# A change to a kernel

A Trainium2 kernel in raw Bass. Each change is traced through the code before it is run; then its result is given, and at the end why.

## The inputs

From the reference program:

~~~python
kernel_name = 'mk_flamingo_gated_d1_seqx_r4_7771a1'
~~~

The reference program's inputs, by name, type and shape:

~~~text
x: float32 [4, 1024, 256]
ctx_1024: float32 [4, 154, 256]
g_xattn: float32 [1]
g_ffn: float32 [1]
L0_xattn_Wq: float32 [256, 256]
L0_xattn_bq: float32 [256]
L0_xattn_Wk: float32 [256, 256]
L0_xattn_bk: float32 [256]
L0_xattn_Wv: float32 [256, 256]
L0_xattn_bv: float32 [256]
L0_xattn_Wo: float32 [256, 256]
L0_xattn_bo: float32 [256]
L0_ffn_w_fc: float32 [1024, 256]
L0_ffn_b_fc: float32 [1024]
L0_ffn_w_proj: float32 [256, 1024]
L0_ffn_b_proj: float32 [256]
~~~

## The kernel

This version passes the check below. Parts that the changes do not touch are left out, as marked.

~~~python
from contextlib import ExitStack
import concourse.bass as bass
from concourse import mybir
ALU = mybir.AluOpType
ACT = mybir.ActivationFunctionType
AX = mybir.AxisListType
F32 = mybir.dt.float32
BF16 = mybir.dt.bfloat16
I16 = mybir.dt.int16
I32 = mybir.dt.int32
P = 128
EXPONENT = 0x7F800000
TINY = 2.0 ** -123
STEP = 2.0 ** -3
INVERSE = 254 << 7
PAIR = 2
MASKED = -1.0e11
EPS = 1e-5
def build(nc, x, ctx_in, g_xattn, g_ffn, Wq, bq, Wk, bk, Wv, bv, Wo, bo, w_fc, b_fc, w_proj, b_proj, out):
    B, S, D = x.shape
    CTX = ctx_in.shape[1]
    HID = w_fc.shape[0]
    BLK = 32
    HEADS, DH = 16, 16
    KC = D // P
    XB, HB = D // BLK, HID // BLK
    HC = HID // P
    T = S // P
    GT = 4
    NG = T // GT
    HALF = HID // 2
    HG = HEADS // 4
    VG = 4 * DH
    RB = -(-CTX // 32)
    ROWS = RB * 32
    R1 = CTX - P
    FIRST = S - CTX
    U = P - R1
    assert KC == 2 and NG == 2 and HC == 8 and HG == 4 and FIRST == (T - 2) * P + U
    UNITS = [(rb, list(range(HG))) for rb in range(RB - 1)] + [(RB - 1, [0, 1]), (RB - 1, [2, 3])]
    NU = len(UNITS)
    KEYS = [min(32 * (rb + 1), CTX) for rb, _ in UNITS]
    SCORES = [(rb, par) for rb in range(RB) for par in range(2)]
    NS = len(SCORES)
    BKEYS = [min(32 * (rb + 1), CTX) for rb in range(RB)]
    def prob_at(rb, hg):
        return HG * sum(BKEYS[:rb]) + hg * BKEYS[rb]
    with ExitStack() as stack:
        def sb(name, shape, dt=F32):
            return stack.enter_context(nc.sbuf_tensor(name, shape, dt))
        def ps(name, shape, dt=F32):
            return stack.enter_context(nc.psum_tensor(name, shape, dt))
        def sem(name):
            return stack.enter_context(nc.semaphore(name))
        ident_b = sb("ident_b", [P, P], BF16)
# ... lines 56 to 81 left out
        wfcT = sb("wfcT", [P, KC, HID], BF16)
# ... lines 83 to 115 left out
        xn = sb("xn", [P, GT, D])
        x_amax = sb("x_amax", [P, GT, XB])
        x_exp = sb("x_exp", [P, GT, XB])
        x_step, x_inv = sb("x_step", [P, GT, XB], BF16), sb("x_inv", [P, GT, XB], BF16)
        xq = sb("xq", [P, GT, D], BF16)
        xqi = sb("xqi", [P, GT, D], I16)
        xqT = sb("xqT", [P, GT, KC, P], BF16)
        h = sb("h", [P, 4, HID])
        h_amax = sb("h_amax", [P, 4, HB])
        h_exp = sb("h_exp", [P, 4, HB])
        h_step, h_inv = sb("h_step", [P, 4, HB], BF16), sb("h_inv", [P, 4, HB], BF16)
        hq = sb("hq", [P, 4, HID], BF16)
        hqi = sb("hqi", [P, 4, HID], I16)
        hqT = sb("hqT", [P, 2, HC, P], BF16)
        fc_ps = [ps(f"fc_ps{i}", [P, HALF]) for i in range(2)]
        hT_ps = ps("hT_ps", [P, HC, P], BF16)
        y_ps = ps("y_ps", [P, 512])
        xT_ps = ps("xT_ps", [P, HC, P], BF16)
# ... lines 134 to 148 left out
        w_amax_done, w_exp_done, w_step_done, w_rounded, wq_done, wT_tr, wT_sb = (
            sem(n) for n in ("w_amax_done", "w_exp_done", "w_step_done", "w_rounded", "wq_done", "wT_tr", "wT_sb"))
# ... lines 151 to 155 left out
        score_mm, max_done, probs_done, pT_tr, pT_sb, pv_mm, rden_done, mrden_done, outs_done, oT_mm, oT_sb = (
            sem(n) for n in ("score_mm", "max_done", "probs_done", "pT_tr", "pT_sb", "pv_mm", "rden_done",
                             "mrden_done", "outs_done", "oT_mm", "oT_sb"))
        resa_mm, resa_done = sem("resa_mm"), sem("resa_done")
        x1_done, bn_done, mv_done, rstd_step, rstd_done, xn_done = (
            sem(n) for n in ("x1_done", "bn_done", "mv_done", "rstd_step", "rstd_done", "xn_done"))
        x_amax_done, x_exp_done, x_step_done, x_rounded, xq_done, xT_tr, xT_sb = (
            sem(n) for n in ("x_amax_done", "x_exp_done", "x_step_done", "x_rounded", "xq_done", "xT_tr", "xT_sb"))
        fc_mm, gelu_done, h_amax_done, h_exp_done, h_step_done, h_rounded, hq_done, hT_tr, hT_sb, y_mm = (
            sem(n) for n in ("fc_mm", "gelu_done", "h_amax_done", "h_exp_done", "h_step_done", "h_rounded",
                             "hq_done", "hT_tr", "hT_sb", "y_mm"))
        y_free = sem("y_free")
        x_groups = x.rearrange("b (g n p) d -> (b g) p n d", p=P, g=NG)
        out_groups = out.rearrange("b (g n p) d -> (b g) p n d", p=P, g=NG)
        def group_of(view, b, g):
            return view[bass.ds(NG * b + g, 1), :, :, :].rearrange("o p n d -> (o p) n d")
        def batch_rows(view, b, first, n):
            return view[bass.ds(b, 1), first:first + n, :].rearrange("o s d -> (o s) d")
        block = stack.enter_context(nc.Block())
        @block.sync
        def _(sp):
            def load_attention(b):
                sp.wait_ge(rowsn_done, b)
                sp.wait_ge(ctxT_tr, b)
                sp.dma_start(rows0[:, :], batch_rows(x, b, FIRST, P)).then_inc(rows_in, 16)
                sp.dma_start(rows1[:, :], batch_rows(x, b, FIRST + P, R1)).then_inc(rows_in, 16)
                sp.dma_start(ctx0[:, :], batch_rows(ctx_in, b, 0, P)).then_inc(ctx_rows_in, 16)
                sp.dma_start(ctx1[:, :], batch_rows(ctx_in, b, P, R1)).then_inc(ctx_rows_in, 16)
            def load_x(b, g, later):
                if later:
                    sp.wait_ge(x1_done, NG * (b - 1) + g + 1)
                sp.dma_start(xin[:, g, :, :], group_of(x_groups, b, g)).then_inc(x_in[g], 16)
            def store(b, g):
                sp.wait_ge(y_free, 1 + T * b + GT * (g + 1))
                sp.dma_start(group_of(out_groups, b, g), result[:, g, :, :]).then_inc(stored[g], 16)
            sp.dma_start(rows0[:, :], batch_rows(x, 0, FIRST, P)).then_inc(rows_in, 16)
            sp.dma_start(rows1[:, :], batch_rows(x, 0, FIRST + P, R1)).then_inc(rows_in, 16)
            sp.dma_start(wk_sb[:, :, :], Wk.rearrange("(c p) n -> p c n", p=P)).then_inc(wk_in, 16)
            sp.dma_start(wq_sb[:, :, :], Wq.rearrange("(c p) n -> p c n", p=P)).then_inc(wq_in, 16)
            sp.dma_start(bv_rows[:, :], bv[None, :].broadcast_to([P, D])).then_inc(bv_in, 16)
            sp.dma_start(wv_sb[:, :, :], Wv.rearrange("(c p) n -> p c n", p=P)).then_inc(wv_in, 16)
            sp.dma_start(bo_rows[:, :], bo[None, :].broadcast_to([P, D])).then_inc(bo_in, 16)
            sp.dma_start(wproj_raw[:, :, :], w_proj.rearrange("(c p) k -> p c k", p=P)).then_inc(wproj_in, 16)
            sp.wait_ge(bias_zeroed, 1)
            sp.dma_start(bias_row[0:65:32, 0:HID], b_fc[None, :].broadcast_to([3, HID])).then_inc(bias_in, 16)
            sp.dma_start(bias_row[0:65:32, HID:HID + D], b_proj[None, :].broadcast_to([3, D])).then_inc(bias_in, 16)
            sp.dma_start(wo_sb[:, :, :], Wo.rearrange("(c p) n -> p c n", p=P)).then_inc(wo_in, 16)
            load_x(0, 0, False)
            load_x(0, 1, False)
            load_attention(1)
            with sp.Fori(0, B - 2) as b:
                for g in range(NG):
                    load_x(b + 1, g, True)
                store(b, 0)
                load_attention(b + 2)
                store(b, 1)
            for g in range(NG):
                load_x(B - 1, g, True)
            for b in (B - 2, B - 1):
                for g in range(NG):
                    store(b, g)
            for g in range(NG):
                sp.wait_ge(stored[g], 16 * B + 16)
        @block.gpsimd
        def _(pool):
            nc.gpsimd.memset(a_mv[:, :, :], 0.0).then_inc(a_mv_zeroed, 1)
            for a in (ident_f, ident_b, first_causal):
# ... lines 223 to 289 left out
        def _(pe):
            mm, tr = nc.tensor.matmul, nc.tensor.transpose
            def turn_ctx(b):
                pe.wait_ge(ctx_rows_in, 32 * b + 32)
                if isinstance(b, int) and b == 0:
                    pe.wait_ge(const_done, 2)
                for c in range(KC):
                    tr(att_c[:, c * CTX:c * CTX + P], ctx0[:, c * P:(c + 1) * P], ident_f[:, :])
                    i = tr(att_c[:, c * CTX + P:(c + 1) * CTX], ctx1[:, c * P:(c + 1) * P], ident_f[0:R1, 0:R1])
                i.then_inc(ctxT_tr, 1)
            def turn_rows(b):
                pe.wait_ge(rowsn_done, b + 1)
                for c in range(KC):
                    tr(att_b[:, c * ROWS:c * ROWS + P], rowsn0[:, c * P:(c + 1) * P], ident_f[:, :])
                    i = tr(att_b[:, c * ROWS + P:c * ROWS + CTX], rowsn1[:, c * P:(c + 1) * P], ident_f[0:R1, 0:R1])
                i.then_inc(rowsT_tr, 1)
            def project_k(b):
                pe.wait_ge(ctxT_sb, b + 1)
                if isinstance(b, int) and b == 0:
                    pe.wait_ge(wk_in, 16)
                else:
                    pe.wait_ge(resa_done, b)
                for c in range(KC):
                    for k in range(KC):
                        i = mm(att_a[:, c * CTX:(c + 1) * CTX], wk_sb[:, k, c * P:(c + 1) * P], ctxT[:, k, :],
                               start=(k == 0), stop=(k == KC - 1))
                i.then_inc(k_mm, 1)
            def project_q(b):
                if isinstance(b, int) and b == 0:
                    pe.wait_ge(wq_in, 16)
                pe.wait_ge(rowsT_sb, b + 1)
                for c in range(KC):
                    for k in range(KC):
                        i = mm(att_b[:, c * ROWS:(c + 1) * ROWS], wq_sb[:, k, c * P:(c + 1) * P], rowsT[:, k, :],
                               start=(k == 0), stop=(k == KC - 1))
                i.then_inc(q_mm, 1)
            def project_v(b):
                if isinstance(b, int) and b == 0:
                    pe.wait_ge(wv_in, 16)
                pe.wait_ge(kT_sb, b + 1)
                for k in range(KC):
                    mm(att_a[:, 0:D], ctxT[:, k, 0:P], wv_sb[:, k, :], start=(k == 0), stop=(k == KC - 1))
                for k in range(KC):
                    i = mm(att_a[0:R1, D:2 * D], ctxT[:, k, P:CTX], wv_sb[:, k, :], start=(k == 0),
                           stop=(k == KC - 1))
                i.then_inc(v_mm, 1)
            def mean_values(b):
                pe.wait_ge(qT_sb, b + 1)
                pe.wait_ge(v_sb, b + 1)
                for hg in range(HG):
                    mean = att_b[64 * (hg % 2):64 * (hg % 2) + 64, hg // 2:hg // 2 + 1]
                    mm(mean, v0[:, hg, 0:VG], inv_ctx[:, :], start=True, stop=False)
                    i = mm(mean, v1[:, hg, 0:VG], inv_ctx[0:R1, :], start=False, stop=True)
                i.then_inc(mean_mm, 1)
            def project_mean(b):
                if isinstance(b, int) and b == 0:
                    pe.wait_ge(wo_in, 16)
                pe.wait_ge(mean_sb, b + 1)
                for c in range(KC):
                    i = mm(att_a[:, 0:D], attT[:, c, 0:P], wo_sb[:, c, :], start=(c == 0), stop=(c == KC - 1))
                i.then_inc(resm_mm, 1)
            def scores(b, s):
                rb, par = SCORES[s]
                n, keys, bank = NS * b + s, BKEYS[rb], score_ps[s % 3]
                if s == 0:
                    if isinstance(b, int) and b == 0:
                        pe.wait_ge(masks_done, 1)
                    pe.wait_ge(resm_done, b + 1)
                if s == 1:
                    pe.wait_ge(mean_sb, b + 1)
                if s >= 3:
                    pe.wait_ge(probs_done, n - 2)
                part = slice(64 * par, 64 * par + 64)
                w = keys - 32 * rb
                for i in range(2):
                    mm(bank[:, i * keys:(i + 1) * keys], qdiag[part, i, rb, :, :], kT[part, i, 0:keys],
                       start=True, stop=False)
                    last = mm(bank[:, i * keys + 32 * rb:(i + 1) * keys], ident_b[:, :], causal[:, 0:w],
                              start=False, stop=True)
                last.then_inc(score_mm, 1)
            def turn_probs(b, u):
                rb, gs = UNITS[u]
                n, keys = NU * b + u, KEYS[u]
                if u == 0:
                    pe.wait_ge(probs_done, NS * b + NS)
                else:
                    pe.wait_ge(pT_sb, n)
                for i, hg in enumerate(gs):
                    at = prob_at(rb, hg)
                    turn = mm if i == 0 and keys == 64 else tr
                    last = turn(att_a[0:min(keys, P), i * P:(i + 1) * P], probs[:, at:at + min(keys, P)],
                                ident_f[:, :])
                    if keys > P:
                        last = tr(att_a[0:keys - P, (2 + i) * P:(3 + i) * P], probs[:, at + P:at + keys],
                                  ident_f[:, :])
                last.then_inc(pT_tr, 1)
            def weigh_values(b, u):
                rb, gs = UNITS[u]
                n, keys = NU * b + u, KEYS[u]
                pe.wait_ge(pT_sb, n + 1)
                for i, hg in enumerate(gs):
                    k = min(keys, P)
                    last = mm(att_b[:, i * (VG + 1):(i + 1) * (VG + 1)], probsT[0:k, i, :], v0[0:k, hg, :],
                              start=True, stop=(keys <= P))
                    if keys > P:
                        last = mm(att_b[:, i * (VG + 1):(i + 1) * (VG + 1)], probsT[0:keys - P, 2 + i, :],
                                  v1[:, hg, :], start=False, stop=True)
                last.then_inc(pv_mm, 1)
            def turn_outs(b, u):
                rb, gs = UNITS[u]
                pe.wait_ge(outs_done, NU * b + u + 1)
                if u >= 1:
                    pe.wait_ge(oT_sb, NU * b + u)
                for i, hg in enumerate(gs):
                    part = slice(64 * (hg % 2), 64 * (hg % 2) + 64)
                    last = mm(att_c[part, 32 * (hg // 2):32 * (hg // 2) + 32], outs[:, i, :, :], fold[:, :],
                              start=True, stop=True)
                last.then_inc(oT_mm, 1)
            def project_attention(b):
                pe.wait_ge(oT_sb, NU * b + NU)
                for t in range(2):
                    first = R1 + P * t
                    for c in range(KC):
                        last = mm(att_a[:, t * D:(t + 1) * D], attT[:, c, first:first + P], wo_sb[:, c, :],
                                  start=(c == 0), stop=(c == KC - 1))
                last.then_inc(resa_mm, 1)
            def turn_x(b, g):
                if isinstance(b, int) and b == 0 and g == 0:
                    pe.wait_ge(wT_sb, 2)
                pe.wait_ge(xq_done, NG * b + g + 1)
                for t in range(GT):
                    for c in range(KC):
                        last = tr(xT_ps[:, KC * t + c, :], xq[:, t, c * P:(c + 1) * P], ident_b[:, :])
                last.then_inc(xT_tr, 1)
            def fc(b, t, first):
                n = T * b + t
                if first and t == 0:
                    pe.wait_ge(wT_sb, 4)
                    pe.wait_ge(bias3_done, 3)
                if t % GT == 0:
                    pe.wait_ge(xT_sb, NG * b + t // GT + 1)
                for s in range(2):
                    if not (first and t == 0):
                        pe.wait_ge(gelu_done, 2 * n - 1 + s)
                    cols = slice(s * HALF, (s + 1) * HALF)
                    mm(fc_ps[s][:, :], ones_b[:, :], bias3[:, cols], start=True, stop=False)
                    for c in range(KC):
                        last = mm(fc_ps[s][:, :], xqT[:, t % GT, c, :], wfcT[:, c, cols], start=False,
                                  stop=(c == KC - 1))
                    last.then_inc(fc_mm, 1)
            def turn_h(b, t):
                pe.wait_ge(hq_done, T * b + t + 1)
                for c in range(HC):
                    last = tr(hT_ps[:, c, :], hq[:, t % 4, c * P:(c + 1) * P], ident_b[:, :])
                last.then_inc(hT_tr, 1)
            def proj(b, t):
                n = T * b + t
                pe.wait_ge(y_free, n + 1)
                mm(y_ps[:, 0:D], ones_b[:, :], bias3[:, HID:HID + D], start=True, stop=False)
                pe.wait_ge(hT_sb, n + 1)
                for c in range(HC):
                    last = mm(y_ps[:, 0:D], hqT[:, t % 2, c, :], wprojT[:, c, :], start=False, stop=(c == HC - 1))
                last.then_inc(y_mm, 1)
            def body(b):
                fc(b, 2, False); project_attention(b); fc(b, 3, False); turn_h(b, 0); turn_ctx(b + 1)
                proj(b, 0); turn_rows(b + 1); project_k(b + 1); turn_h(b, 1); project_q(b + 1)
                project_v(b + 1); proj(b, 1); turn_x(b, 1); mean_values(b + 1); fc(b, 4, False)
                project_mean(b + 1); turn_h(b, 2); fc(b, 5, False); proj(b, 2); turn_h(b, 3)
                scores(b + 1, 0); fc(b, 6, False); scores(b + 1, 1); scores(b + 1, 2); proj(b, 3)
                scores(b + 1, 3); scores(b + 1, 4); scores(b + 1, 5); turn_h(b, 4); scores(b + 1, 6)
                scores(b + 1, 7); scores(b + 1, 8); scores(b + 1, 9); fc(b, 7, False); turn_probs(b + 1, 0)
                weigh_values(b + 1, 0); proj(b, 4); turn_probs(b + 1, 1); turn_outs(b + 1, 0)
                weigh_values(b + 1, 1); turn_probs(b + 1, 2); turn_h(b, 5); turn_outs(b + 1, 1)
                weigh_values(b + 1, 2); proj(b, 5); turn_h(b, 6); turn_probs(b + 1, 3); turn_x(b + 1, 0)
                turn_outs(b + 1, 2); weigh_values(b + 1, 3); turn_probs(b + 1, 4); fc(b + 1, 0, False)
                turn_outs(b + 1, 3); weigh_values(b + 1, 4); proj(b, 6); turn_probs(b + 1, 5)
                fc(b + 1, 1, False); turn_h(b, 7); turn_outs(b + 1, 4); weigh_values(b + 1, 5); proj(b, 7)
                turn_outs(b + 1, 5)
            def last_body(b):
                project_attention(b); turn_h(b, 0); fc(b, 2, False); proj(b, 0); turn_h(b, 1)
                fc(b, 3, False); turn_x(b, 1); proj(b, 1); fc(b, 4, False); fc(b, 5, False); turn_h(b, 2)
                fc(b, 6, False); proj(b, 2); turn_h(b, 3); fc(b, 7, False); proj(b, 3); turn_h(b, 4)
                proj(b, 4); turn_h(b, 5); proj(b, 5); turn_h(b, 6); proj(b, 6); turn_h(b, 7); proj(b, 7)
            def turn_weight(k):
                pe.wait_ge(wq_done, k // 2 + 1)
                for c in range(HC):
                    last = tr(w_ps[k][:, c, :], (hq[:, c // 4, (c % 4) * D + k * P:(c % 4) * D + (k + 1) * P] if k < 2
                                                 else hq[:, k, c * P:(c + 1) * P]), ident_b[:, :])
                last.then_inc(wT_tr, 1)
            turn_ctx(0); project_k(0); turn_rows(0); project_q(0); project_v(0); mean_values(0)
            project_mean(0); scores(0, 0); scores(0, 1); scores(0, 2); scores(0, 3); turn_weight(0)
            scores(0, 4); scores(0, 5); scores(0, 6); turn_weight(1); scores(0, 7); scores(0, 8)
            scores(0, 9); turn_probs(0, 0); weigh_values(0, 0); turn_probs(0, 1); turn_weight(2)
            turn_outs(0, 0); weigh_values(0, 1); turn_x(0, 0); turn_probs(0, 2); turn_outs(0, 1)
            turn_weight(3); weigh_values(0, 2); turn_probs(0, 3); fc(0, 0, True); turn_outs(0, 2)
            weigh_values(0, 3); turn_probs(0, 4); turn_outs(0, 3); weigh_values(0, 4); turn_probs(0, 5)
            fc(0, 1, True); turn_outs(0, 4); weigh_values(0, 5); turn_outs(0, 5)
            with pe.Fori(0, B - 1) as b:
                body(b)
            last_body(B - 1)
        @block.scalar
        def _(act):
            run = nc.scalar.activation
            def norm_rows(b):
                act.wait_ge(rows_in, 32 * b + 32)
                act.wait_ge(a_rstd_done, b + 1)
                run(rowsn0[:, :], rows0[:, :], ACT.Identity, bias=a_shift[:, 0:1], scale=a_rstd[:, 0:1])
                run(rowsn1[:, :], rows1[:, :], ACT.Identity, bias=a_shift[0:R1, 1:2], scale=a_rstd[0:R1, 1:2])\
                    .then_inc(rowsn_done, 1)
            def copy_ctxT(b):
                act.wait_ge(ctxT_tr, b + 1)
                run(ctxT[:, :, :], att_c[:, 0:KC * CTX], ACT.Copy).then_inc(ctxT_sb, 1)
            def copy_kT(b):
                if isinstance(b, int) and b == 0:
                    act.wait_ge(bkq_in, 32)
                act.wait_ge(k_mm, b + 1)
                for c in range(KC):
                    last = run(kT[:, c, :], att_a[:, c * CTX:(c + 1) * CTX], ACT.Identity, bias=bk_sb[:, c:c + 1])
                last.then_inc(kT_sb, 1)
            def copy_rowsT(b):
                if isinstance(b, int) and b == 0:
                    act.wait_ge(zeroed, 12)
                act.wait_ge(rowsT_tr, b + 1)
                run(rowsT[:, :, 0:CTX], att_b[:, 0:KC * ROWS].rearrange("p (c r) -> p c r", c=KC)[:, :, 0:CTX],
                    ACT.Copy).then_inc(rowsT_sb, 1)
            def spread_q(b):
                if isinstance(b, int) and b == 0:
                    act.wait_ge(masks_done, 2)
                act.wait_ge(q_mm, b + 1)
                for c in range(KC):
                    for j in range(4):
                        last = run(qdiag[:, c, :, j, :], att_b[:, c * ROWS:(c + 1) * ROWS].rearrange(
                            "p (n r) -> p n r", r=32), ACT.Identity, bias=bq_spread[:, c, j:j + 1],
                            scale=query_mask[:, j:j + 1])
                last.then_inc(qT_sb, 1)
            def spread_mean(b):
                act.wait_ge(mean_mm, b + 1)
                run(attT[:, :, 0:P], att_b[:, 0:KC, None].broadcast_to([P, KC, P]), ACT.Copy).then_inc(mean_sb, 1)
            def exp_scores(b, s):
                rb, par = SCORES[s]
                keys = BKEYS[rb]
                act.wait_ge(max_done, NS * b + s + 1)
                for i in range(2):
                    at = prob_at(rb, 2 * i + par)
                    last = run(probs[:, at:at + keys], score_ps[s % 3][:, i * keys:(i + 1) * keys], ACT.Exp,
                               bias=neg_max[:, rb, par, i:i + 1])
                last.then_inc(probs_done, 1)
            def copy_probsT(b, u):
                gs, keys = UNITS[u][1], KEYS[u]
                act.wait_ge(pT_tr, NU * b + u + 1)
                w, k = len(gs) * P, min(keys, P)
                last = run(probsT[0:k, 0:len(gs), :], att_a[0:k, 0:w], ACT.Copy)
                if keys > P:
                    last = run(probsT[0:keys - P, 2:4, :], att_a[0:keys - P, 2 * P:4 * P], ACT.Copy)
                last.then_inc(pT_sb, 1)
            def norm_x(b, g):
                act.wait_ge(rstd_done, NG * b + g + 1)
                for t in range(GT):
                    last = run(xn[:, t, :].rearrange("p (n w k) -> p n k w", w=BLK, k=PAIR),
                               xt[:, g, t, :].rearrange("p (n k w) -> p n k w", w=BLK, k=PAIR), ACT.Identity,
                               bias=shift[:, t:t + 1], scale=rstd[:, t:t + 1])
                last.then_inc(xn_done, 1)
            def copy_xT(b, g):
                act.wait_ge(xT_tr, NG * b + g + 1)
                run(xqT[:, :, :, :], xT_ps[:, :, :], ACT.Copy).then_inc(xT_sb, 1)
            def gelu(b, t):
                n = T * b + t
                for s in range(2):
                    act.wait_ge(fc_mm, 2 * n + s + 1)
                    run(h[:, t % 4, s * HALF:(s + 1) * HALF], fc_ps[s][:, :], ACT.Gelu).then_inc(gelu_done, 1)
            def copy_hT(b, t):
                act.wait_ge(hT_tr, T * b + t + 1)
                run(hqT[:, t % 2, :, :], hT_ps[:, :, :], ACT.Copy).then_inc(hT_sb, 1)
            def body(b):
                gelu(b, 2); copy_hT(b, 0); copy_ctxT(b + 1); gelu(b, 3); norm_rows(b + 1); norm_x(b, 1)
                copy_rowsT(b + 1); copy_hT(b, 1); copy_kT(b + 1); spread_q(b + 1); copy_xT(b, 1)
                spread_mean(b + 1); gelu(b, 4); copy_hT(b, 2); gelu(b, 5); copy_hT(b, 3); gelu(b, 6)
                exp_scores(b + 1, 0); exp_scores(b + 1, 1); exp_scores(b + 1, 2); exp_scores(b + 1, 3)
                exp_scores(b + 1, 4); exp_scores(b + 1, 5); exp_scores(b + 1, 6); exp_scores(b + 1, 7)
                copy_hT(b, 4); exp_scores(b + 1, 8); exp_scores(b + 1, 9); copy_probsT(b + 1, 0)
                norm_x(b + 1, 0); copy_probsT(b + 1, 1); copy_probsT(b + 1, 2); copy_hT(b, 5); gelu(b, 7)
                copy_probsT(b + 1, 3); copy_xT(b + 1, 0); copy_hT(b, 6); copy_probsT(b + 1, 4)
                gelu(b + 1, 0); copy_probsT(b + 1, 5); copy_hT(b, 7); gelu(b + 1, 1)
            def last_body(b):
                gelu(b, 2); copy_hT(b, 0); norm_x(b, 1); gelu(b, 3); copy_hT(b, 1); copy_xT(b, 1)
                gelu(b, 4); gelu(b, 5); copy_hT(b, 2); gelu(b, 6); copy_hT(b, 3); gelu(b, 7); copy_hT(b, 4)
                copy_hT(b, 5); copy_hT(b, 6); copy_hT(b, 7)
            act.dma_start(ctx0[:, :], batch_rows(ctx_in, 0, 0, P)).then_inc(ctx_rows_in, 16)
            act.dma_start(ctx1[:, :], batch_rows(ctx_in, 0, P, R1)).then_inc(ctx_rows_in, 16)
            as_cols = "(c p) -> p c"
            for a, source in ((bk_sb, bk), (bq_sb, bq)):
                act.dma_start(a[:, :], source.rearrange(as_cols, p=P), allow_slow_non_contiguous=True)\
                    .then_inc(bkq_in, 16)
            act.dma_start(wfc_raw[:, :, :], w_fc.rearrange("(c p) d -> p c d", p=P)).then_inc(wfc_in, 16)
            def first_bias_part():
                act.wait_ge(bias_in, 32)
                run(bias3[:, 0:HID].rearrange("a (n w k) -> a n k w", w=BLK, k=PAIR),
                    bias_row[:, 0:HID].rearrange("a (n k w) -> a n k w", w=BLK, k=PAIR), ACT.Copy)
                run(bias3[:, HID:HID + D], bias_row[:, HID:HID + D], ACT.Copy).then_inc(bias3_done, 1)
            def second_bias_part():
                act.wait_ge(bias_split, 1)
                run(bias3[32:33, :], bias_rest[32:33, :], ACT.Copy).then_inc(bias3_done, 1)
            def tanh_gates():
                act.wait_ge(gates_in, 32)
                run(tanh_g[:, :], gates[:, :], ACT.Tanh).then_inc(tanh_done, 1)
            def copy_weight(k):
                act.wait_ge(wT_tr, k + 1)
                if k < 2:
                    run(wfcT[:, k, :].rearrange("p (n w k) -> p n k w", w=BLK, k=PAIR),
                        w_ps[k].rearrange("p c (n k w) -> p (c n) k w", w=BLK, k=PAIR), ACT.Copy).then_inc(wT_sb, 1)
                else:
                    run(wprojT[:, :, (k - 2) * P:(k - 1) * P], w_ps[k], ACT.Copy).then_inc(wT_sb, 1)
            copy_ctxT(0); norm_rows(0); copy_kT(0); copy_rowsT(0); spread_q(0); tanh_gates(); spread_mean(0)
            exp_scores(0, 0); first_bias_part(); exp_scores(0, 1); exp_scores(0, 2); copy_weight(0)
            exp_scores(0, 3); norm_x(0, 0); exp_scores(0, 4); exp_scores(0, 5); exp_scores(0, 6)
            exp_scores(0, 7); exp_scores(0, 8); exp_scores(0, 9); second_bias_part(); copy_probsT(0, 0)
            copy_probsT(0, 1); copy_weight(1); copy_weight(2); copy_probsT(0, 2); copy_xT(0, 0)
            copy_weight(3); copy_probsT(0, 3); gelu(0, 0); copy_probsT(0, 4); copy_probsT(0, 5); gelu(0, 1)
            with act.Fori(0, B - 1) as b:
                body(b)
            last_body(B - 1)
        @block.vector
        def _(dve):
            tt, ts, red = nc.vector.tensor_tensor, nc.vector.tensor_scalar, nc.vector.tensor_reduce
            def paired(a):
                return a.rearrange("p t (n w k) -> p (t n) w k", w=BLK, k=PAIR)
            def over_block(magic):
                pairs = magic.rearrange("p t (n o k) -> p (t n) o k", o=1, k=PAIR)
                return pairs.broadcast_to([P, pairs.shape[1], BLK, PAIR])
# ... lines 619 to 633 left out
            def mean_residual(b, later):
# ... lines 635 to 637 left out
                if later:
                    dve.wait_ge(x1_done, NG * b)
                nc.vector.scalar_tensor_tensor(out=res_mean[:, :], in0=att_a[:, 0:D], scalar=tanh_g[:, 0:1],
                                               in1=gated_bo[:, :], op0=ALU.mult, op1=ALU.add).then_inc(resm_done, 1)
            def max_scores(b, s):
                rb, par = SCORES[s]
                keys = BKEYS[rb]
                dve.wait_ge(score_mm, NS * b + s + 1)
                red(neg_max[:, rb, par, :], score_ps[s % 3][:, 0:2 * keys].rearrange("p (g k) -> p g k", k=keys),
                    AX.X, ALU.max, negate=True).then_inc(max_done, 1)
            def weigh_outs(b, u):
                gs = len(UNITS[u][1])
# ... lines 650 to 667 left out
            def att_residual(b):
                dve.wait_ge(x1_done, NG * b + 2)
                dve.wait_ge(resa_mm, b + 1)
                nc.vector.scalar_tensor_tensor(out=xt[:, 1, 2:4, :], in0=att_a[:, :].rearrange("p (t d) -> p t d", t=2),
# ... lines 672 to 684 left out
            def quant_x_max(b, g):
                n = NG * b + g
                dve.wait_ge(xn_done, n + 1)
                red(x_amax[:, :, :].rearrange("p t (n k) -> p (t n) k", k=PAIR),
                    xn[:, :, :].rearrange("p t (n w k) -> p (t n) k w", w=BLK, k=PAIR), AX.X, ALU.max,
                    apply_absolute_value=True).then_inc(x_amax_done, 1)
            def quant_x_exp(b, g):
                n = NG * b + g
                dve.wait_ge(x_amax_done, n + 1)
                ts(x_exp[:, :, :].bitcast(I32), x_amax[:, :, :].bitcast(I32), EXPONENT, None, ALU.bitwise_and)\
                    .then_inc(x_exp_done, 1)
            def quant_x_step(b, g):
                n = NG * b + g
                dve.wait_ge(x_exp_done, n + 1)
                ts(x_step[:, :, :], x_exp[:, :, :], TINY, STEP, ALU.max, ALU.mult).then_inc(x_step_done, 1)
                dve.wait_ge(x_step_done, 2 * n + 1)
                ts(x_inv[:, :, :].bitcast(I16), x_step[:, :, :].bitcast(I16), -1, INVERSE, ALU.mult, ALU.add)\
                    .then_inc(x_step_done, 1)
            def quant_x_round(b, g):
                n = NG * b + g
                dve.wait_ge(x_step_done, 2 * n + 2)
                tt(paired(xqi[:, :, :]), paired(xn[:, :, :]), over_block(x_inv[:, :, :]), ALU.mult).then_inc(x_rounded, 1)
            def quant_x_scale(b, g):
                n = NG * b + g
                dve.wait_ge(x_rounded, n + 1)
                tt(paired(xq[:, :, :]), paired(xqi[:, :, :]), over_block(x_step[:, :, :]), ALU.mult)\
                    .then_inc(xq_done, 1)
            def quant_h_max(b, t):
                n = T * b + t
                dve.wait_ge(gelu_done, 2 * n + 2)
                red(h_amax[:, t % 4, :].rearrange("p (n k) -> p n k", k=PAIR),
                    h[:, t % 4, :].rearrange("p (n w k) -> p n k w", w=BLK, k=PAIR), AX.X, ALU.max,
                    apply_absolute_value=True).then_inc(h_amax_done, 1)
            def quant_h_exp(b, t):
                n = T * b + t
                dve.wait_ge(h_amax_done, n + 1)
                ts(h_exp[:, t % 4, :].bitcast(I32), h_amax[:, t % 4, :].bitcast(I32), EXPONENT, None, ALU.bitwise_and)\
                    .then_inc(h_exp_done, 1)
            def quant_h_step(b, t):
                n = T * b + t
                dve.wait_ge(h_exp_done, n + 1)
                ts(h_step[:, t % 4, :], h_exp[:, t % 4, :], TINY, STEP, ALU.max, ALU.mult)\
                    .then_inc(h_step_done, 1)
                dve.wait_ge(h_step_done, 2 * n + 1)
                ts(h_inv[:, t % 4, :].bitcast(I16), h_step[:, t % 4, :].bitcast(I16), -1, INVERSE, ALU.mult, ALU.add)\
                    .then_inc(h_step_done, 1)
            def quant_h_round(b, t):
                n = T * b + t
                dve.wait_ge(h_step_done, 2 * n + 2)
                tt(paired(hqi[:, t % 4:t % 4 + 1, :]), paired(h[:, t % 4:t % 4 + 1, :]),
                   over_block(h_inv[:, t % 4:t % 4 + 1, :]), ALU.mult).then_inc(h_rounded, 1)
            def quant_h_scale(b, t):
                n = T * b + t
                dve.wait_ge(h_rounded, n + 1)
                tt(paired(hq[:, t % 4:t % 4 + 1, :]), paired(hqi[:, t % 4:t % 4 + 1, :]),
                   over_block(h_step[:, t % 4:t % 4 + 1, :]), ALU.mult).then_inc(hq_done, 1)
            def add_y(b, t):
                g = t // GT
                if t % GT == 0:
                    dve.wait_ge(stored[g], 16 * b + 16)
                dve.wait_ge(y_mm, T * b + t + 1)
                nc.vector.scalar_tensor_tensor(out=result[:, g, t % GT, :], in0=y_ps[:, 0:D], scalar=tanh_g[:, 1:2],
                                               in1=xt[:, g, t % GT, :], op0=ALU.mult, op1=ALU.add)\
                    .then_inc(y_free, 1)
# ... lines 749 to 770 left out
            def last_body(b):
                quant_h_max(b, 1); quant_h_exp(b, 1); att_residual(b); quant_h_step(b, 1); stats_x(b, 1)
                quant_h_round(b, 1); quant_h_max(b, 2); quant_h_scale(b, 1); add_y(b, 0); quant_x_max(b, 1)
                quant_h_exp(b, 2); quant_x_exp(b, 1); quant_x_step(b, 1); quant_x_round(b, 1)
                quant_h_step(b, 2); quant_x_scale(b, 1); quant_h_max(b, 3); quant_h_round(b, 2)
                quant_h_exp(b, 3); add_y(b, 1); quant_h_step(b, 3); quant_h_scale(b, 2)
                quant_h_round(b, 3); quant_h_max(b, 4); quant_h_scale(b, 3); quant_h_exp(b, 4)
                quant_h_max(b, 5); quant_h_step(b, 4); quant_h_exp(b, 5); quant_h_round(b, 4)
                quant_h_max(b, 6); quant_h_scale(b, 4); add_y(b, 2); quant_h_step(b, 5)
                quant_h_exp(b, 6); quant_h_max(b, 7); quant_h_round(b, 5); add_y(b, 3); quant_h_step(b, 6)
                quant_h_exp(b, 7); quant_h_scale(b, 5); quant_h_round(b, 6); quant_h_step(b, 7)
                add_y(b, 4); quant_h_scale(b, 6); quant_h_round(b, 7); add_y(b, 5); quant_h_scale(b, 7)
                add_y(b, 6); add_y(b, 7)
            def quant_w_max(i):
                dve.wait_ge(*((wfc_in, 16), (wproj_in, 16))[i])
                red(w_amax[:, i, :], w_raw[i].rearrange("p c (k w) -> p (c k) w", w=BLK), AX.X, ALU.max,
                    apply_absolute_value=True).then_inc(w_amax_done, 1)
            def quant_w_exp(i):
                dve.wait_ge(w_amax_done, i + 1)
                ts(w_exp[:, i, :].bitcast(I32), w_amax[:, i, :].bitcast(I32), EXPONENT, None, ALU.bitwise_and)\
                    .then_inc(w_exp_done, 1)
# ... lines 792 to 797 left out
            def quant_w_round(i):
                dve.wait_ge(w_step_done, 2 * i + 2)
                tt(wqi[:, i, :].rearrange("p (n w k) -> p n k w", w=BLK, k=PAIR),
                   w_raw[i].rearrange("p c (n k w) -> p (c n) k w", w=BLK, k=PAIR),
                   w_inv[:, i, :].rearrange("p (n k o) -> p n k o", k=PAIR, o=1)
                   .broadcast_to([P, HC * XB // PAIR, PAIR, BLK]), ALU.mult).then_inc(w_rounded, 1)
            def quant_w_scale(i):
                dve.wait_ge(w_rounded, i + 1)
                tt(paired(hq[:, 2 * i:2 * i + 2, :]), paired(wqi[:, i:i + 1, :]),
                   over_block(w_step[:, i:i + 1, :]), ALU.mult).then_inc(wq_done, 1)
            w_raw = (wfc_raw[:, :, :], wproj_raw[:, :, :])
            nc.vector.memset(bias_row[:, :], 0.0).then_inc(bias_zeroed, 1)
            dve.sem_inc(y_free, 1)
            for g in range(NG):
                dve.sem_inc(stored[g], 16)
            nc.vector.memset(head_mask[:, :], 0.0).then_inc(mask_step, 1)
            dve.wait_ge(a_mv_zeroed, 1)
            def make_masks():
                dve.wait_ge(mask_step, 1)
                dve.wait_ge(const_done, 5)
# ... lines 818 to 825 left out
            def spread_bq():
                dve.wait_ge(bkq_in, 32)
                dve.wait_ge(masks_done, 1)
                tt(bq_spread[:, :, :], bq_sb[:, :, None].broadcast_to([P, KC, 4]),
                   query_mask[:, None, :].broadcast_to([P, KC, 4]), ALU.mult).then_inc(masks_done, 1)
# ... lines 831 to 837 left out
            def second_bias_part():
                dve.wait_ge(bias_split, 1)
                nc.vector.tensor_copy(bias3[64:65, :], bias_rest[64:65, :]).then_inc(bias_split, 1)
            def second_bias_rest():
                dve.wait_ge(bias_split, 2)
                tt(bias_rest[64:65, :], bias_rest[64:65, :], bias3[64:65, :], ALU.subtract).then_inc(bias_split, 1)
            def third_bias_part():
                dve.wait_ge(bias_split, 3)
                nc.vector.tensor_copy(bias3[64:65, :], bias_rest[64:65, :]).then_inc(bias3_done, 1)
            def gate_bo():
                dve.wait_ge(tanh_done, 1)
                dve.wait_ge(bo_in, 16)
                ts(gated_bo[:, :], bo_rows[:, :], tanh_g[:, 0:1], None, ALU.mult).then_inc(gbo_done, 1)
# ... lines 851 to 864 left out
_INS = ["x", "ctx_1024", "g_xattn", "g_ffn", "L0_xattn_Wq", "L0_xattn_bq", "L0_xattn_Wk", "L0_xattn_bk",
        "L0_xattn_Wv", "L0_xattn_bv", "L0_xattn_Wo", "L0_xattn_bo", "L0_ffn_w_fc", "L0_ffn_b_fc",
        "L0_ffn_w_proj", "L0_ffn_b_proj"]
def kernel(**inputs):
# ... lines 869 to 873 left out
    for name in _INS:
        a = np.ascontiguousarray(inputs[name])
        arrays[f"in_{name}"] = a
        args.append(nc.dram_tensor(f"in_{name}", a.shape, mybir.dt.from_np(a.dtype), kind="ExternalInput").ap())
    x = inputs["x"]
    args.append(nc.dram_tensor("out_0", x.shape, mybir.dt.from_np(x.dtype), kind="ExternalOutput").ap())
# ... lines 880 to 882 left out
~~~

## The check

Each version is built for the chip and then run in the instruction-level simulator with its race detector on. The run must end, and the outputs must be finite and agree with the reference within bounds. A version can fail by a data race, a semaphore race, a deadlock, NaN or inf, wrong values, a read of memory that it has not written, or a refusal by the build. The simulator fills memory that was never written with NaN and refuses most reads of bytes that still belong to an earlier tile. The race detector takes semaphore waits and drains, with what follows from them, as order. Queue order serves between TensorE's matmuls and transposes, except in the row-tile case below; on another engine it does not order a compute instruction's write after an earlier compute instruction's read, whatever the distance. It also counts as data races, when nothing orders them, two engines on one PSUM bank and 32-partition quadrant, reads included; two matmuls from different row tiles of one tiling mode into one bank and quadrant; and two Pool instructions in which different Q7 cores both read or both write the same 16 partitions, the cores being counted from each operand's start partition. A wait on an engine's compute instruction covers its earlier compute instructions. Most reads of SBUF or PSUM bytes last written under another tensor's name are refused, padding included.

## Change 1, to the kernel above

~~~diff
--- before.py
+++ after.py
@@ -119,7 +119,7 @@
         x_step, x_inv = sb("x_step", [P, GT, XB], BF16), sb("x_inv", [P, GT, XB], BF16)
         xq = sb("xq", [P, GT, D], BF16)
         xqi = sb("xqi", [P, GT, D], I16)
-        xqT = sb("xqT", [P, GT, KC, P], BF16)
+        xqT = sb("xqT", [P, NG, GT * KC, P], BF16)
         h = sb("h", [P, 4, HID])
         h_amax = sb("h_amax", [P, 4, HB])
         h_exp = sb("h_exp", [P, 4, HB])
@@ -159,11 +159,13 @@
         resa_mm, resa_done = sem("resa_mm"), sem("resa_done")
         x1_done, bn_done, mv_done, rstd_step, rstd_done, xn_done = (
             sem(n) for n in ("x1_done", "bn_done", "mv_done", "rstd_step", "rstd_done", "xn_done"))
-        x_amax_done, x_exp_done, x_step_done, x_rounded, xq_done, xT_tr, xT_sb = (
-            sem(n) for n in ("x_amax_done", "x_exp_done", "x_step_done", "x_rounded", "xq_done", "xT_tr", "xT_sb"))
-        fc_mm, gelu_done, h_amax_done, h_exp_done, h_step_done, h_rounded, hq_done, hT_tr, hT_sb, y_mm = (
+        x_amax_done, x_exp_done, x_step_done, x_rounded, xq_done = (
+            sem(n) for n in ("x_amax_done", "x_exp_done", "x_step_done", "x_rounded", "xq_done"))
+        xT_sb = [sem(f"xT_sb{g}") for g in range(NG)]
+        hT_sb = [sem(f"hT_sb{i}") for i in range(2)]
+        fc_mm, gelu_done, h_amax_done, h_exp_done, h_step_done, h_rounded, hq_done, y_mm = (
             sem(n) for n in ("fc_mm", "gelu_done", "h_amax_done", "h_exp_done", "h_step_done", "h_rounded",
-                             "hq_done", "hT_tr", "hT_sb", "y_mm"))
+                             "hq_done", "y_mm"))
         y_free = sem("y_free")
         x_groups = x.rearrange("b (g n p) d -> (b g) p n d", p=P, g=NG)
         out_groups = out.rearrange("b (g n p) d -> (b g) p n d", p=P, g=NG)
@@ -185,6 +187,17 @@
                 if later:
                     sp.wait_ge(x1_done, NG * (b - 1) + g + 1)
                 sp.dma_start(xin[:, g, :, :], group_of(x_groups, b, g)).then_inc(x_in[g], 16)
+            def turn_x(b, g):
+                sp.wait_ge(xq_done, NG * b + g + 1)
+                if b >= 1:
+                    sp.wait_ge(fc_mm, 2 * (T * (b - 1) + GT * (g + 1)))
+                sp.dma_start_transpose(xqT[:, g, :, :], xq[:, :, :].rearrange("p t d -> p (t d)")).then_inc(xT_sb[g], 16)
+            def turn_h(b, t):
+                n = T * b + t
+                sp.wait_ge(hq_done, n + 1)
+                if n >= 2:
+                    sp.wait_ge(y_mm, n - 1)
+                sp.dma_start_transpose(hqT[:, t % 2, :, :], hq[:, t % 4, :]).then_inc(hT_sb[t % 2], 16)
             def store(b, g):
                 sp.wait_ge(y_free, 1 + T * b + GT * (g + 1))
                 sp.dma_start(group_of(out_groups, b, g), result[:, g, :, :]).then_inc(stored[g], 16)
@@ -203,17 +216,30 @@
             load_x(0, 0, False)
             load_x(0, 1, False)
             load_attention(1)
-            with sp.Fori(0, B - 2) as b:
-                for g in range(NG):
-                    load_x(b + 1, g, True)
+            turn_x(0, 0)
+            turn_h(0, 0)
+            for b in range(B):
+                more = b + 1 < B
+                if more:
+                    load_x(b + 1, 0, True)
+                turn_h(b, 1)
+                turn_x(b, 1)
+                if more:
+                    load_x(b + 1, 1, True)
+                turn_h(b, 2)
+                turn_h(b, 3)
+                if b + 2 < B:
+                    load_attention(b + 2)
+                turn_h(b, 4)
                 store(b, 0)
-                load_attention(b + 2)
+                turn_h(b, 5)
+                turn_h(b, 6)
+                if more:
+                    turn_x(b + 1, 0)
+                turn_h(b, 7)
+                if more:
+                    turn_h(b + 1, 0)
                 store(b, 1)
-            for g in range(NG):
-                load_x(B - 1, g, True)
-            for b in (B - 2, B - 1):
-                for g in range(NG):
-                    store(b, g)
             for g in range(NG):
                 sp.wait_ge(stored[g], 16 * B + 16)
         @block.gpsimd
@@ -413,63 +439,50 @@
                         last = mm(att_a[:, t * D:(t + 1) * D], attT[:, c, first:first + P], wo_sb[:, c, :],
                                   start=(c == 0), stop=(c == KC - 1))
                 last.then_inc(resa_mm, 1)
-            def turn_x(b, g):
-                if isinstance(b, int) and b == 0 and g == 0:
-                    pe.wait_ge(wT_sb, 2)
-                pe.wait_ge(xq_done, NG * b + g + 1)
-                for t in range(GT):
-                    for c in range(KC):
-                        last = tr(xT_ps[:, KC * t + c, :], xq[:, t, c * P:(c + 1) * P], ident_b[:, :])
-                last.then_inc(xT_tr, 1)
             def fc(b, t, first):
                 n = T * b + t
                 if first and t == 0:
                     pe.wait_ge(wT_sb, 4)
                     pe.wait_ge(bias3_done, 3)
                 if t % GT == 0:
-                    pe.wait_ge(xT_sb, NG * b + t // GT + 1)
+                    pe.wait_ge(xT_sb[t // GT % NG], 16 * (b + t // T + 1))
                 for s in range(2):
                     if not (first and t == 0):
                         pe.wait_ge(gelu_done, 2 * n - 1 + s)
                     cols = slice(s * HALF, (s + 1) * HALF)
                     mm(fc_ps[s][:, :], ones_b[:, :], bias3[:, cols], start=True, stop=False)
                     for c in range(KC):
-                        last = mm(fc_ps[s][:, :], xqT[:, t % GT, c, :], wfcT[:, c, cols], start=False,
+                        last = mm(fc_ps[s][:, :], xqT[:, t // GT % NG, KC * (t % GT) + c, :], wfcT[:, c, cols], start=False,
                                   stop=(c == KC - 1))
                     last.then_inc(fc_mm, 1)
-            def turn_h(b, t):
-                pe.wait_ge(hq_done, T * b + t + 1)
-                for c in range(HC):
-                    last = tr(hT_ps[:, c, :], hq[:, t % 4, c * P:(c + 1) * P], ident_b[:, :])
-                last.then_inc(hT_tr, 1)
             def proj(b, t):
                 n = T * b + t
                 pe.wait_ge(y_free, n + 1)
                 mm(y_ps[:, 0:D], ones_b[:, :], bias3[:, HID:HID + D], start=True, stop=False)
-                pe.wait_ge(hT_sb, n + 1)
+                pe.wait_ge(hT_sb[t % 2], 16 * (T // 2 * b + t // 2 + 1))
                 for c in range(HC):
                     last = mm(y_ps[:, 0:D], hqT[:, t % 2, c, :], wprojT[:, c, :], start=False, stop=(c == HC - 1))
                 last.then_inc(y_mm, 1)
             def body(b):
-                fc(b, 2, False); project_attention(b); fc(b, 3, False); turn_h(b, 0); turn_ctx(b + 1)
-                proj(b, 0); turn_rows(b + 1); project_k(b + 1); turn_h(b, 1); project_q(b + 1)
-                project_v(b + 1); proj(b, 1); turn_x(b, 1); mean_values(b + 1); fc(b, 4, False)
-                project_mean(b + 1); turn_h(b, 2); fc(b, 5, False); proj(b, 2); turn_h(b, 3)
+                fc(b, 2, False); project_attention(b); fc(b, 3, False); turn_ctx(b + 1)
+                proj(b, 0); turn_rows(b + 1); project_k(b + 1); project_q(b + 1)
+                project_v(b + 1); proj(b, 1); mean_values(b + 1); fc(b, 4, False)
+                project_mean(b + 1); fc(b, 5, False); proj(b, 2)
                 scores(b + 1, 0); fc(b, 6, False); scores(b + 1, 1); scores(b + 1, 2); proj(b, 3)
-                scores(b + 1, 3); scores(b + 1, 4); scores(b + 1, 5); turn_h(b, 4); scores(b + 1, 6)
+                scores(b + 1, 3); scores(b + 1, 4); scores(b + 1, 5); scores(b + 1, 6)
                 scores(b + 1, 7); scores(b + 1, 8); scores(b + 1, 9); fc(b, 7, False); turn_probs(b + 1, 0)
                 weigh_values(b + 1, 0); proj(b, 4); turn_probs(b + 1, 1); turn_outs(b + 1, 0)
-                weigh_values(b + 1, 1); turn_probs(b + 1, 2); turn_h(b, 5); turn_outs(b + 1, 1)
-                weigh_values(b + 1, 2); proj(b, 5); turn_h(b, 6); turn_probs(b + 1, 3); turn_x(b + 1, 0)
+                weigh_values(b + 1, 1); turn_probs(b + 1, 2); turn_outs(b + 1, 1)
+                weigh_values(b + 1, 2); proj(b, 5); turn_probs(b + 1, 3)
                 turn_outs(b + 1, 2); weigh_values(b + 1, 3); turn_probs(b + 1, 4); fc(b + 1, 0, False)
                 turn_outs(b + 1, 3); weigh_values(b + 1, 4); proj(b, 6); turn_probs(b + 1, 5)
-                fc(b + 1, 1, False); turn_h(b, 7); turn_outs(b + 1, 4); weigh_values(b + 1, 5); proj(b, 7)
+                fc(b + 1, 1, False); turn_outs(b + 1, 4); weigh_values(b + 1, 5); proj(b, 7)
                 turn_outs(b + 1, 5)
             def last_body(b):
-                project_attention(b); turn_h(b, 0); fc(b, 2, False); proj(b, 0); turn_h(b, 1)
-                fc(b, 3, False); turn_x(b, 1); proj(b, 1); fc(b, 4, False); fc(b, 5, False); turn_h(b, 2)
-                fc(b, 6, False); proj(b, 2); turn_h(b, 3); fc(b, 7, False); proj(b, 3); turn_h(b, 4)
-                proj(b, 4); turn_h(b, 5); proj(b, 5); turn_h(b, 6); proj(b, 6); turn_h(b, 7); proj(b, 7)
+                project_attention(b); fc(b, 2, False); proj(b, 0)
+                fc(b, 3, False); proj(b, 1); fc(b, 4, False); fc(b, 5, False)
+                fc(b, 6, False); proj(b, 2); fc(b, 7, False); proj(b, 3)
+                proj(b, 4); proj(b, 5); proj(b, 6); proj(b, 7)
             def turn_weight(k):
                 pe.wait_ge(wq_done, k // 2 + 1)
                 for c in range(HC):
@@ -480,7 +493,7 @@
             project_mean(0); scores(0, 0); scores(0, 1); scores(0, 2); scores(0, 3); turn_weight(0)
             scores(0, 4); scores(0, 5); scores(0, 6); turn_weight(1); scores(0, 7); scores(0, 8)
             scores(0, 9); turn_probs(0, 0); weigh_values(0, 0); turn_probs(0, 1); turn_weight(2)
-            turn_outs(0, 0); weigh_values(0, 1); turn_x(0, 0); turn_probs(0, 2); turn_outs(0, 1)
+            turn_outs(0, 0); weigh_values(0, 1); turn_probs(0, 2); turn_outs(0, 1)
             turn_weight(3); weigh_values(0, 2); turn_probs(0, 3); fc(0, 0, True); turn_outs(0, 2)
             weigh_values(0, 3); turn_probs(0, 4); turn_outs(0, 3); weigh_values(0, 4); turn_probs(0, 5)
             fc(0, 1, True); turn_outs(0, 4); weigh_values(0, 5); turn_outs(0, 5)
@@ -549,31 +562,25 @@
                                xt[:, g, t, :].rearrange("p (n k w) -> p n k w", w=BLK, k=PAIR), ACT.Identity,
                                bias=shift[:, t:t + 1], scale=rstd[:, t:t + 1])
                 last.then_inc(xn_done, 1)
-            def copy_xT(b, g):
-                act.wait_ge(xT_tr, NG * b + g + 1)
-                run(xqT[:, :, :, :], xT_ps[:, :, :], ACT.Copy).then_inc(xT_sb, 1)
             def gelu(b, t):
                 n = T * b + t
+                act.wait_ge(h_rounded, n + 1)
                 for s in range(2):
                     act.wait_ge(fc_mm, 2 * n + s + 1)
                     run(h[:, t % 4, s * HALF:(s + 1) * HALF], fc_ps[s][:, :], ACT.Gelu).then_inc(gelu_done, 1)
-            def copy_hT(b, t):
-                act.wait_ge(hT_tr, T * b + t + 1)
-                run(hqT[:, t % 2, :, :], hT_ps[:, :, :], ACT.Copy).then_inc(hT_sb, 1)
             def body(b):
-                gelu(b, 2); copy_hT(b, 0); copy_ctxT(b + 1); gelu(b, 3); norm_rows(b + 1); norm_x(b, 1)
-                copy_rowsT(b + 1); copy_hT(b, 1); copy_kT(b + 1); spread_q(b + 1); copy_xT(b, 1)
-                spread_mean(b + 1); gelu(b, 4); copy_hT(b, 2); gelu(b, 5); copy_hT(b, 3); gelu(b, 6)
+                gelu(b, 2); copy_ctxT(b + 1); gelu(b, 3); norm_rows(b + 1); norm_x(b, 1)
+                copy_rowsT(b + 1); copy_kT(b + 1); spread_q(b + 1)
+                spread_mean(b + 1); gelu(b, 4); gelu(b, 5); gelu(b, 6)
                 exp_scores(b + 1, 0); exp_scores(b + 1, 1); exp_scores(b + 1, 2); exp_scores(b + 1, 3)
                 exp_scores(b + 1, 4); exp_scores(b + 1, 5); exp_scores(b + 1, 6); exp_scores(b + 1, 7)
-                copy_hT(b, 4); exp_scores(b + 1, 8); exp_scores(b + 1, 9); copy_probsT(b + 1, 0)
-                norm_x(b + 1, 0); copy_probsT(b + 1, 1); copy_probsT(b + 1, 2); copy_hT(b, 5); gelu(b, 7)
-                copy_probsT(b + 1, 3); copy_xT(b + 1, 0); copy_hT(b, 6); copy_probsT(b + 1, 4)
-                gelu(b + 1, 0); copy_probsT(b + 1, 5); copy_hT(b, 7); gelu(b + 1, 1)
+                exp_scores(b + 1, 8); exp_scores(b + 1, 9); copy_probsT(b + 1, 0)
+                norm_x(b + 1, 0); copy_probsT(b + 1, 1); copy_probsT(b + 1, 2); gelu(b, 7)
+                copy_probsT(b + 1, 3); copy_probsT(b + 1, 4)
+                gelu(b + 1, 0); copy_probsT(b + 1, 5); gelu(b + 1, 1)
             def last_body(b):
-                gelu(b, 2); copy_hT(b, 0); norm_x(b, 1); gelu(b, 3); copy_hT(b, 1); copy_xT(b, 1)
-                gelu(b, 4); gelu(b, 5); copy_hT(b, 2); gelu(b, 6); copy_hT(b, 3); gelu(b, 7); copy_hT(b, 4)
-                copy_hT(b, 5); copy_hT(b, 6); copy_hT(b, 7)
+                gelu(b, 2); norm_x(b, 1); gelu(b, 3)
+                gelu(b, 4); gelu(b, 5); gelu(b, 6); gelu(b, 7)
             act.dma_start(ctx0[:, :], batch_rows(ctx_in, 0, 0, P)).then_inc(ctx_rows_in, 16)
             act.dma_start(ctx1[:, :], batch_rows(ctx_in, 0, P, R1)).then_inc(ctx_rows_in, 16)
             as_cols = "(c p) -> p c"
@@ -603,7 +610,7 @@
             exp_scores(0, 0); first_bias_part(); exp_scores(0, 1); exp_scores(0, 2); copy_weight(0)
             exp_scores(0, 3); norm_x(0, 0); exp_scores(0, 4); exp_scores(0, 5); exp_scores(0, 6)
             exp_scores(0, 7); exp_scores(0, 8); exp_scores(0, 9); second_bias_part(); copy_probsT(0, 0)
-            copy_probsT(0, 1); copy_weight(1); copy_weight(2); copy_probsT(0, 2); copy_xT(0, 0)
+            copy_probsT(0, 1); copy_weight(1); copy_weight(2); copy_probsT(0, 2)
             copy_weight(3); copy_probsT(0, 3); gelu(0, 0); copy_probsT(0, 4); copy_probsT(0, 5); gelu(0, 1)
             with act.Fori(0, B - 1) as b:
                 body(b)
@@ -735,7 +742,7 @@
                    over_block(h_inv[:, t % 4:t % 4 + 1, :]), ALU.mult).then_inc(h_rounded, 1)
             def quant_h_scale(b, t):
                 n = T * b + t
-                dve.wait_ge(h_rounded, n + 1)
+                dve.wait_ge(h_rounded, n + 5)
                 tt(paired(hq[:, t % 4:t % 4 + 1, :]), paired(hqi[:, t % 4:t % 4 + 1, :]),
                    over_block(h_step[:, t % 4:t % 4 + 1, :]), ALU.mult).then_inc(hq_done, 1)
             def add_y(b, t):
@@ -808,6 +815,7 @@
             w_raw = (wfc_raw[:, :, :], wproj_raw[:, :, :])
             nc.vector.memset(bias_row[:, :], 0.0).then_inc(bias_zeroed, 1)
             dve.sem_inc(y_free, 1)
+            dve.sem_inc(h_rounded, 4)
             for g in range(NG):
                 dve.sem_inc(stored[g], 16)
             nc.vector.memset(head_mask[:, :], 0.0).then_inc(mask_step, 1)
~~~

### Trace

1. The diff, hunk by hunk.
 - `xqT` goes from [P, GT, KC, P] to [P, NG, GT*KC, P] bf16, adding 2 KiB per partition.
 - `xT_tr` and `hT_tr` go; `xT_sb` and `hT_sb` become lists of two semaphores.
 - SP gains `turn_x` and `turn_h` (DMA transposes); its Fori becomes an unrolled Python loop.
 - PE loses both turns; `fc` and `proj` get new waits and a new `xqT` index.
 - ACT loses `copy_xT` and `copy_hT`; `gelu` gains `act.wait_ge(h_rounded, n + 1)`.
 - DVE: `quant_h_scale` waits for n + 5, and `dve.sem_inc(h_rounded, 4)` is added.

2. Operands of the transposes. `xq` and `hq` are bf16 in SBUF, [128, 1024] each; the destinations are SBUF, [128, 8, 128]. SP is an HWDGE engine, and the Trainium skill's DMA page asks for a 2-byte dtype, an SBUF destination and a partition count that is a multiple of 16. All hold. The page also warns about two transposing streams in flight; every transpose here is on SP, so there is one stream. How the builder maps a 2-D source to a 3-D destination is not printed; the natural reading is out[p, c, r] = in[r, 128c + p].

3. Index check. Column 256t + 128c of flattened `xq` is block 2t + c. `fc` reads `xqT[:, t // GT % NG, KC * (t % GT) + c, :]`, which is block 2t + c of the group. For t = 5 that is group 1, blocks 2 and 3. `hqT[:, t % 2, c, :]` takes column block c of `hq`, as the removed PE turns did.

4. Semaphore counts. `xT_sb[g]` gets 16 per batch, and `fc` waits for 16*(b + 1) since t // T is 0. `hT_sb[t % 2]` gets four DMAs per batch: n = 0 waits for 16, n = 7 for 64, n = 8 for 80. Can two DMAs in flight share one? `turn_h` n waits `y_mm` >= n - 1, so proj n-2 has finished and had waited for the previous full count. `turn_x(b, g)` waits `fc_mm` >= 2*(8(b-1) + 4(g+1)), after the `fc` that waited. Neither mixes increments.

5. Destination reuse. The same two waits cover the last PE read of the `hqT` slot (proj n-2) and of the `xqT` group (`fc(b-1, 3)` or `fc(b-1, 7)`).

6. `h_rounded`. It starts at 4. gelu n waits for n + 1: n = 0 to 3 pass on the initial 4; n = 4 needs 5, so round 0 is done; n = 11 needs 12, so round 7 is done. That releases the h slot, and covers the earlier max, exp and step reads of n-4. `quant_h_scale` n needs n + 5, hence round n done. The `sem_inc` precedes every round in DVE's order, and round 0 follows gelu 0, which itself waits for the initial value. No increment can stand in for another.

7. Does `quant_h_scale` n overwrite `hq` slot n % 4 while DMA n-4 reads it? In PE's `body`, `proj(b, 0)` precedes `fc(b, 4)`, 1 before 5, 2 before 6, 3 before 7, `proj(b, 4)` before `fc(b + 1, 0)`, 5 before `fc(b + 1, 1)`, and 6 and 7 before the next trip's `fc` 2 and 3. Each proj waits for its full DMA count; then `fc_mm`, `gelu_done` and `quant_h_max` carry that to DVE.

8. PE's `last_body` differs: `fc(b, 6)` precedes `proj(b, 2)` and `fc(b, 7)` precedes `proj(b, 3)`. DVE's printed `last_body` has `add_y(b, 2)` and `add_y(b, 3)` before `quant_h_step(b, 6)`, `quant_h_round(b, 6)` and `quant_h_scale(b, 6)`; slot 3's step, round and scale also follow `add_y(b, 3)`. `add_y` waits on `y_mm`, so the DMA and scale n-4 are complete. `quant_h_max(b, 6)` and `quant_h_exp(b, 6)` come earlier but touch only buffers whose readers step 6 covers.

9. `xq` is single. `norm_x(b, 1)` follows `gelu(b, 2)`, whose `fc(b, 2)` follows `fc(b, 0)`, which waits on `xT_sb[0]`. `norm_x(b + 1, 0)` follows `gelu(b, 6)`, after `fc(b, 4)` with `xT_sb[1]`. Through `xn_done` DVE learns the DMA read is over, and so are the old reads of `xn`, `x_step` and `xqi`. This holds without the unseen DVE `body`.

10. Waits lost with the removed blocks. `turn_x` had `pe.wait_ge(wT_sb, 2)`. Could `turn_weight(3)` need it, if `w_ps[3]` shares a bank with `w_ps[1]`? Preceding `pT_sb` waits reach only `copy_probsT(0, 1)`, before `copy_weight(1)`. The `w_ps` definition is left out. The old wait for 2 suggests `xT_ps` is `w_ps[1]`; the old code put `turn_x(0, 0)` before `turn_weight(3)` with no wait for `copy_xT(0, 0)`, so `w_ps[3]` cannot then be `xT_ps`. The sharing looks excluded, though by inference.

11. ACT's lost waits carried PE progress. `copy_hT(b, 5)` before `gelu(b, 7)` implied `proj(b, 4)` had passed its `y_free` wait; `copy_probsT(b + 1, 2)` stands there still, and `turn_probs(b + 1, 2)` follows `proj(b, 4)`.

12. Deadlock on SP? Start: `turn_x(0, 0)` feeds `fc(0, 0)`, then `turn_h(0, 0)`; batch-1 x loads come later and nothing printed needs them sooner. Trip b: h1, x1, h2, h3, attention load, h4, `store(b, 0)`. The load needs `norm_rows(b + 1)` and `turn_ctx(b + 1)`, both early in body b. The store needs `add_y(b, 3)`, hence no transpose after h3. h6 needs proj 4; `turn_x(b + 1, 0)` then releases `fc(b + 1, 0)`, ahead of `proj(b, 6)`. `turn_h(b + 1, 0)` needs proj (b, 6), already fed by h6. `store(b, 1)` needs h7, issued earlier. `add_y(b + 1, 4)` needs that store, issued before `turn_h(b + 1, 1)`. Last trip: `more` is false and h1 to h7 match PE's proj order. No printed cycle; DVE's `body` is unseen.

13. Stores and loads. `store(b + 1, g)` follows `add_y`, which waited on `stored[g]`; x loads keep their `x1_done` wait. Unrolling preserves the counts.

14. Weighing. No fault follows from printed lines. The riskiest access is the DMA read of `hq` against `quant_h_scale` four tiles later, closed by `pe.wait_ge(hT_sb[t % 2], ...)` ahead of the later `fc`, and at the end by `add_y`. Remaining doubt rests on `w_ps`, the unseen DVE `body` and the builder's transpose form. The forecast is a pass.

Verdict before the run: it passes the check (chance of passing: 77 in 100).

### Result

The version passed the check. It also gave the right result on a Trainium2 chip.

## Why change 1 passed

A near version failed with a semaphore race:

~~~text
SemaphoreRace: SP (I-79) increments semaphore 185:hT_sb from 16 to 32 and is not ordered after PE (I-681)'s wait for it >= 16, which can be met by SP (I-75) (incremented it to 16) and also by this update: on hardware the wait may pass after either.
~~~

From that version to this one:

~~~diff
--- before.py
+++ after.py
@@ -160,9 +160,11 @@
         x1_done, bn_done, mv_done, rstd_step, rstd_done, xn_done = (
             sem(n) for n in ("x1_done", "bn_done", "mv_done", "rstd_step", "rstd_done", "xn_done"))
-        x_amax_done, x_exp_done, x_step_done, x_rounded, xq_done, xT_sb = (
-            sem(n) for n in ("x_amax_done", "x_exp_done", "x_step_done", "x_rounded", "xq_done", "xT_sb"))
-        fc_mm, gelu_done, h_amax_done, h_exp_done, h_step_done, h_rounded, hq_done, hT_sb, y_mm = (
+        x_amax_done, x_exp_done, x_step_done, x_rounded, xq_done = (
+            sem(n) for n in ("x_amax_done", "x_exp_done", "x_step_done", "x_rounded", "xq_done"))
+        xT_sb = [sem(f"xT_sb{g}") for g in range(NG)]
+        hT_sb = [sem(f"hT_sb{i}") for i in range(2)]
+        fc_mm, gelu_done, h_amax_done, h_exp_done, h_step_done, h_rounded, hq_done, y_mm = (
             sem(n) for n in ("fc_mm", "gelu_done", "h_amax_done", "h_exp_done", "h_step_done", "h_rounded",
-                             "hq_done", "hT_sb", "y_mm"))
+                             "hq_done", "y_mm"))
         y_free = sem("y_free")
         x_groups = x.rearrange("b (g n p) d -> (b g) p n d", p=P, g=NG)
@@ -190,5 +192,5 @@
                 if b >= 1:
                     sp.wait_ge(fc_mm, 2 * (T * (b - 1) + GT * (g + 1)))
-                sp.dma_start_transpose(xqT[:, g, :, :], xq[:, :, :].rearrange("p t d -> p (t d)")).then_inc(xT_sb, 16)
+                sp.dma_start_transpose(xqT[:, g, :, :], xq[:, :, :].rearrange("p t d -> p (t d)")).then_inc(xT_sb[g], 16)
             def turn_h(b, t):
                 n = T * b + t
@@ -196,5 +198,5 @@
                 if n >= 2:
                     sp.wait_ge(y_mm, n - 1)
-                sp.dma_start_transpose(hqT[:, t % 2, :, :], hq[:, t % 4, :]).then_inc(hT_sb, 16)
+                sp.dma_start_transpose(hqT[:, t % 2, :, :], hq[:, t % 4, :]).then_inc(hT_sb[t % 2], 16)
             def store(b, g):
                 sp.wait_ge(y_free, 1 + T * b + GT * (g + 1))
@@ -444,5 +446,5 @@
                     pe.wait_ge(bias3_done, 3)
                 if t % GT == 0:
-                    pe.wait_ge(xT_sb, 16 * (NG * b + t // GT + 1))
+                    pe.wait_ge(xT_sb[t // GT % NG], 16 * (b + t // T + 1))
                 for s in range(2):
                     if not (first and t == 0):
@@ -458,5 +460,5 @@
                 pe.wait_ge(y_free, n + 1)
                 mm(y_ps[:, 0:D], ones_b[:, :], bias3[:, HID:HID + D], start=True, stop=False)
-                pe.wait_ge(hT_sb, 16 * (n + 1))
+                pe.wait_ge(hT_sb[t % 2], 16 * (T // 2 * b + t // 2 + 1))
                 for c in range(HC):
                     last = mm(y_ps[:, 0:D], hqT[:, t % 2, c, :], wprojT[:, c, :], start=False, stop=(c == HC - 1))
@@ -563,4 +565,5 @@
             def gelu(b, t):
                 n = T * b + t
+                act.wait_ge(h_rounded, n + 1)
                 for s in range(2):
                     act.wait_ge(fc_mm, 2 * n + s + 1)
@@ -740,5 +743,5 @@
             def quant_h_scale(b, t):
                 n = T * b + t
-                dve.wait_ge(h_rounded, n + 1)
+                dve.wait_ge(h_rounded, n + 5)
                 tt(paired(hq[:, t % 4:t % 4 + 1, :]), paired(hqi[:, t % 4:t % 4 + 1, :]),
                    over_block(h_step[:, t % 4:t % 4 + 1, :]), ALU.mult).then_inc(hq_done, 1)
@@ -813,4 +816,5 @@
             nc.vector.memset(bias_row[:, :], 0.0).then_inc(bias_zeroed, 1)
             dve.sem_inc(y_free, 1)
+            dve.sem_inc(h_rounded, 4)
             for g in range(NG):
                 dve.sem_inc(stored[g], 16)
~~~

The easiest place to break was completion counting for the transposes. `turn_h` has no reuse wait for its first two tiles (`if n >= 2:`), so the first two DMAs can both be in flight. In the near version both incremented one `hT_sb`, and `proj(0, 0)` waited for 16. The message names that: SP I-75 takes it to 16, I-79 to 32, and PE I-681's wait for >= 16 can be met by either; that these are `turn_h(0, 0)`, `turn_h(0, 1)` and `proj(0, 0)` is likely.

The Trainium skill's DMA page supplies the hardware rule: up to 16 engines finish independently, so two DMAs sharing a semaphore can fill each other's count.

Here `.then_inc(hT_sb[t % 2], 16)` separates neighbours, and the next DMA on the same semaphore, n + 2, waits for `y_mm` >= n + 1. That means proj n has finished, and with it its `pe.wait_ge(hT_sb[t % 2], 16 * (T // 2 * b + t // 2 + 1))`. `xT_sb[g]` is guarded the same way by `fc_mm`.

Removing `copy_hT` and PE's `turn_h` also removed an order of ACT behind DVE's reads of `h`. In `last_body`, `fc(b, 6)` precedes `proj(b, 2)` in both versions, but the `turn_h(b, 2)` on PE and the `copy_hT(b, 2)` on ACT that stood before `fc(b, 6)` and `gelu(b, 6)` are gone, so `act.wait_ge(h_rounded, n + 1)` with the initial 4 is what holds `gelu(b, 6)` behind `quant_h_round(b, 2)`. The near version's message does not test that (not run).

The trace in hindsight. The forecast was right. Step 4 decided it: separate semaphores, 64 after four DMAs and 80 for n = 8, with each repeat behind the reader's wait. Step 6 closed the reuse of `h`: n = 11 needs 12, which is 4 plus eight rounds, so round 7 is done. Step 10 rested on the left-out `w_ps` definition, steps 7 and 12 partly on the left-out DVE `body`, and step 2 on a natural reading of the transpose's shape. The pass settles these for the checker, and the correct chip result supports the transpose layout. Step 14 called the `hq` read riskiest, while the near run shows that the completion semaphore was the closer danger.

To carry over. When PE transposes copied out by ACT become DMA transposes, check that no two DMAs in flight increment one semaphore that a partial count waits on, and list the reuse orders the removed copies carried, such as `gelu` behind the rounding of the tile four back.
